# A change to a kernel

A Trainium2 kernel in raw Bass. Each change is traced through the code before it is run; then its result is given, and at the end why.

## The inputs

From the reference program:

~~~python
kernel_name = 'mk_xattn_ffn_d1_seqx_r2_d8b2bf'
~~~

The reference program's inputs, by name, type and shape:

~~~text
x: float32 [8, 512, 512]
ctx_1024: float32 [8, 512, 512]
L0_xattn_Wq: float32 [512, 512]
L0_xattn_bq: float32 [512]
L0_xattn_Wk: float32 [512, 512]
L0_xattn_bk: float32 [512]
L0_xattn_Wv: float32 [512, 512]
L0_xattn_bv: float32 [512]
L0_xattn_Wo: float32 [512, 512]
L0_xattn_bo: float32 [512]
L0_ffn_w1: float32 [2048, 512]
L0_ffn_b1: float32 [2048]
L0_ffn_w2: float32 [512, 2048]
L0_ffn_b2: float32 [512]
~~~

## The kernel

This version passes the check below. Parts that the changes do not touch are left out, as marked.

~~~python
import math
from contextlib import ExitStack
import concourse.bass as bass
from concourse import mybir
ALU = mybir.AluOpType
ACT = mybir.ActivationFunctionType
AX = mybir.AxisListType
F32, F32R, BF16 = mybir.dt.float32, mybir.dt.float32r, mybir.dt.bfloat16
I32, U8, I8 = mybir.dt.int32, mybir.dt.uint8, mybir.dt.int8
BYTES = {F32: 4, F32R: 4, I32: 4, BF16: 2, U8: 1, I8: 1}
P = 128
HALF = 64
# ... lines 13 to 17 left out
class Count:
    def __init__(self, sem):
        self.sem, self.before, self.inside, self.turns = sem, 0, 0, 0
    def loop(self, i, first, each):
        self.each, self.first = each, first
        self.before, self.inside, self.turns = self.before + self.inside - first * each, 0, i * each
    def end(self, trips):
        assert self.inside == self.each, (self.inside, self.each)
        self.before, self.inside, self.turns = self.before + self.each * (self.first + trips), 0, 0
    def link(self, eng, instruction):
        instruction.then_inc(self.sem, 1)
        self.inside += 1
        eng.wait_ge(self.sem, self.turns + (self.before + self.inside))
def build(nc, x, ctx_in, wq, bq, wk, bk, wv, bv, wo, bo, w1, b1, w2, b2, out):
    B, S, D = x.shape
    F = w1.shape[0]
    DK = D // HEADS
    KT = D // P
    HG = P // DK
    TT = S // P
    FT = F // P
    NT = B * TT
# ... lines 40 to 48 stand in the diff
    fill_back = {1: [("O", 1)], 2: [("O", 2)], 3: [("O", 3)]}
    fill_first = {0: [("v", 3), ("k", 1)], 1: [("q", 1)], 2: [("v", 2)], 3: [("K", 2)]}
    small_first = {13: [("Wo", 0), ("Wo", 1)], 14: [("Wo", 2), ("Wo", 3)]}
    fill_next = {7: [("V", 0)], 8: [("V", 1)], 9: [("V", 2)], 10: [("V", 3)], 11: [("K", 0)], 12: [("K", 1)],
                 13: [("Q", 0)], 14: [("Q", 1)]}
    fill_small = {5 + t: [("C", t)] for t in range(TT)} | {9 + t: [("X", t)] for t in range(TT)}
# ... lines 55 to 70 left out
    def batch_uses(b):
        return [use for u in range(UN) for use in small_uses(b, u) + main_uses(b, u)]
    def is_back(u, use):
        return use in fill_back.get(u, [])
    def is_next(u, use):
        return use in fill_next.get(u, []) + fill_small.get(u, [])
    ends = [("o", TT - 1)]
    ALL, SPLIT, GROUPS, OTHERS = "WCXKQkqVvOo", "WCX", "KQkq", "WCXVvOo"
    RING = 2
    HALVES = (range(HG // 2), range(HG // 2, HG))
    ring_uses = ([(None, use) for use in before_loop] + [(b, use) for b in range(B) for use in batch_uses(b)]
                 + [(B, use) for use in ends])
    ring_number = {pair: i for i, pair in enumerate(ring_uses)}
    assert len(ring_number) == len(ring_uses)
    def count(uses, kinds):
        return len([use for use in uses if use[0][0] in kinds])
    def number(kinds, b, use):
        return len([1 for _, (kind, _) in ring_uses[:ring_number[b, use]] if kind[0] in kinds])
    BEFORE_GROUPS = count(before_loop, GROUPS)
    BEFORE_OTHERS = count(before_loop, OTHERS)
    ALL_OTHERS = len([1 for _, (kind, _) in ring_uses if kind[0] in OTHERS])
    def ring_place(b, use):
        return (ring_number[b, use] - len(before_loop)) % RING
    with ExitStack() as stack:
        def sem(name):
            return stack.enter_context(nc.semaphore(name))
        start = (nc.sbuf_base + 31) // 32 * 32
        at = [start]
        def sb(name, shape, dt, where=None):
            size = (math.prod(shape[1:]) * BYTES[dt] + 31) // 32 * 32
            here = at[0] if where is None else where
            if where is None:
                at[0] += size
            return nc.alloc_sbuf_tensor_at(name, shape, dt, offset=here)
        ident = sb("ident", [P, P], F32)
# ... lines 106 to 108 left out
        bq_c, bq_s, bk_c = (sb(n, [P, KT], F32) for n in ("bq_c", "bq_s", "bk_c"))
# ... lines 110 to 116 left out
        W, WT_at = {}, {}
        for n in "qkvo":
            WT_at[n] = at[0]
            W[n] = [sb(f"W{n}T_{part}", [P, KT, D], F32R) for part in ("hi", "lo")]
        xT_at = at[0]
        xT = [sb(f"xT_{part}", [P, KT, S], F32R) for part in ("hi", "lo")]
        cT = [sb(f"cT_{part}", [P, KT, S], F32R) for part in ("hi", "lo")]
# ... lines 124 to 127 left out
        vN = sb("v", [P, 2, TT, D], F32)
        probs = sb("probs", [P, 4, HG, P], F32)
        pT = sb("pT", [P, 3, HG * P], F32)
        attn_at = at[0]
        aT = [sb(f"aT_{part}", [P, KT, S], F32R) for part in ("hi", "lo")]
# ... lines 133 to 138 left out
        neg_max = sb("neg_max", [P, 4, HG], F32)
        row_sum = sb("row_sum", [P, 4, HG], F32)
        recip = sb("recip", [P, 4, HG], F32)
        stats6 = sb("stats6", [P, TT, 6], F32)
        mean_var = sb("mean_var", [P, TT, 2], F32)
        rs_v = sb("rs_v", [P, TT], F32)
        rs_y = sb("rs_y", [P, TT], I32)
        rs_t = sb("rs_t", [P, TT], F32)
        rs_mh = sb("rs_mh", [P, TT], F32)
# ... lines 148 to 211 left out
        W2_FREE = kept_places.index(x_nat_at + 2 * D * 4) // STAYS
# ... lines 213 to 215 left out
        x1_res = sb("x1_res", [P, 2, TT, D], F32, spare_at)
        ORDER = [B - 1] + list(range(B - 1))
        banks = stack.enter_context(nc.psum_tensor("banks", [P, 8, 512], F32))
        score_bank = [banks[:, h, :] for h in range(HG)]
# ... lines 220 to 226 stand in the diff
            return (banks_67 + banks_45)[number] if number < TT else banks_67[number % 2]
        def sum_bank(k, t):
            return banks[:, k % 2 * TT + t, :]
        LAST_TILES = 5
        W2_PARTS, W2_AHEAD = KT * FT // 4, 4
        h_dram = nc.dram_tensor("h_groups", (B - 1, FT // 4, P, max(GROUP), S), F32, kind="Internal").ap()
        x1_dram = nc.dram_tensor("x1_rows", (NT, P, D), F32, kind="Internal").ap()
        w_in = {n: sem(f"w_in_{n}") for n in "qkvo"}
        small_in = sem("small_in")
        bv_in, bo_in = sem("bv_in"), sem("bo_in")
        x_in = sem("x_in")
        c_in = sem("c_in")
        res_in = [sem(f"res_in{t}") for t in range(TT)]
        x1_out = [sem(f"x1_out{t}") for t in range(TT)]
        ident_zero = sem("ident_zero")
# ... lines 242 to 252 stand in the diff
        band_ready = sem("band_ready")
        max_ready = sem("max_ready")
        exps_ready = sem("exps_ready")
        recip_ready = sem("recip_ready")
# ... lines 257 to 273 left out
        x1_res_in = [[sem(f"x1_res_in{i}_{t}") for t in range(TT)] for i in range(2)]
# ... lines 275 to 290 left out
        h_back = [[sem(f"h_back{g}_{q}") for q in range(QT)] for g in range(2)]
# ... lines 292 to 302 left out
        def _(sp):
            def load_wrapping(dst, b, signal):
                sp.dma_start(dst[0:HALF], x_rows(b, S - HALF, HALF)).then_inc(signal, 16)
                sp.dma_start(dst[HALF:P], x_rows(b, 0, HALF)).then_inc(signal, 16)
            def x_rows(b, first, n):
                return x[bass.ds(b, 1), first:first + n, :].rearrange("b r d -> (b r) d")
            def c_rows(b, t):
                return ctx_in[bass.ds(b, 1), t * P:(t + 1) * P, :].rearrange("b r d -> (b r) d")
            def load_x(b):
                load_wrapping(x_nat[:, 0, :], b, x_in)
                sp.dma_start(x_nat[:, 1:TT, :],
                             x[bass.ds(b, 1), HALF:S - HALF, :].rearrange("b (t p) d -> p (b t) d", p=P)
                             ).then_inc(x_in, 16)
# ... lines 316 to 322 left out
                    sp.dma_start(res[:, t, :], x_rows(b, t * P - HALF, P)).then_inc(res_in[t], 16)
            def store_x1(b, t):
                sp.wait_ge(x1_ready, b * TT + (t + 1))
# ... lines 326 to 337 stand in the diff
            sp.dma_start(bo_row[:, :], bo.partition_broadcast(P)).then_inc(bo_in, 16)
            for t in range(TT):
                load_res(0, t)
# ... lines 341 to 350 left out
            def batch(b, first, last):
                if b < KT:
                    load_w2_rows(b)
                if not first:
# ... lines 355 to 365 left out
                if last:
# ... lines 367 to 369 left out
                    sp.wait_ge(work_ready, number(ALL, b, ("Q", KT - 1)) + 1)
                    sp.dma_start(w2_nat[:, :, :], w2.rearrange("(m p) f -> p m f", p=P)).then_inc(w2_in, 16)
                elif b + 2 < B:
                    sp.wait_ge(work_ready, number(ALL, b, ("X", TT - 1)) + 1)
                    load_x(b + 2)
                    load_c(b + 2)
            sp.wait_ge(work_ready, before_loop.index(("X", TT - 1)) + 1)
            load_x(1)
# ... lines 378 to 382 left out
            with nc.allow_non_contiguous_dma(reason="2560 biases, once"):
# ... lines 384 to 433 left out
        def _(pool):
            own = Count(pool_own)
            pool.memset(three_halves[:, :], 1.5)
            pool.memset(ident[:, :], 0.0).then_inc(ident_zero, 1)
            pool.wait_ge(ident_zero, 1)
            own.link(pool, pool.affine_select(out=ident[:, :], in_=ident[:, :], compare_op=ALU.not_equal, fill=1.0,
                                              base=0, pattern=[[-1, P]], channel_multiplier=1))
            pool.tensor_copy(ident_b[:, :], ident[:, :]).then_inc(ident_ready, 1)
            own.link(pool, pool.memset(below[:, :], 1.0))
            own.link(pool, pool.affine_select(out=below[:, :], in_=below[:, :], compare_op=ALU.is_gt, fill=0.0,
                                              base=0, pattern=[[-1, P]], channel_multiplier=1))
            own.link(pool, pool.memset(outside[:, :], 1.0))
            own.link(pool, pool.affine_select(out=outside[0:HALF, :], in_=outside[0:HALF, :], compare_op=ALU.is_gt,
                                              fill=0.0, base=0, pattern=[[-1, P]], channel_multiplier=1))
            own.link(pool, pool.affine_select(out=outside[HALF:P, :], in_=outside[HALF:P, :], compare_op=ALU.is_ge,
                                              fill=0.0, base=-HALF, pattern=[[1, P]], channel_multiplier=-1))
            own.link(pool, pool.memset(sides_T[:, :, :], 1.0))
            own.link(pool, pool.affine_select(out=sides_T[:, 0, :], in_=sides_T[:, 0, :], compare_op=ALU.is_ge,
                                              fill=0.0, base=0, pattern=[[-1, P]], channel_multiplier=1))
            own.link(pool, pool.affine_select(out=sides_T[:, 1, :], in_=sides_T[:, 1, :], compare_op=ALU.is_gt,
                                              fill=0.0, base=0, pattern=[[1, P]], channel_multiplier=-1))
            pool.memset(far[:, :], FAR).then_inc(masks_ready, 1)
# ... lines 456 to 474 stand in the diff
                                                  mean_var[:, t, 0:1].to_broadcast([P, D]), ALU.subtract))
                pool.tensor_tensor(x_nat[:, t, :], x_nat[:, t, :], y[:, t:t + 1].to_broadcast([P, D]), ALU.mult
                                   ).then_inc(x_normed, 1)
            def second_side(b, u):
                pool.wait_ge(pT_ready, b * UN + (u + 1))
                pool.tensor_tensor(pT[:, 2, :].rearrange("p (h q) -> p h q", h=HG),
                                   pT[:, 0, :].rearrange("p (h q) -> p h q", h=HG),
                                   sides_T[:, 1, :].unsqueeze(1).to_broadcast([P, HG, P]), ALU.mult).then_inc(pT_second, 1)
            def normalise(b, u):
# ... lines 484 to 486 left out
                pool.tensor_tensor(probs[:, r, :, :], probs[:, r, :, :],
                                   recip[:, r, :].unsqueeze(2).to_broadcast([P, HG, P]), ALU.mult
                                   ).then_inc(probs_ready, 1)
            def batch(b, first, last):
                for u in range(UN):
# ... lines 492 to 495 left out
                    elif not last:
# ... lines 497 to 499 left out
                    if not last:
                        if u in (5, 6):
                            newton(b + 1, u - 5)
                        if 7 <= u < 7 + TT:
# ... lines 504 to 511 stand in the diff
            for b in range(1, B - 1):
                batch(b, False, False)
            batch(B - 1, False, True)
# ... lines 515 to 524 left out
        def _(pe):
            def three(bank, lhs, rhs, steps, ready, wait_for_last=None):
                n = 0
                for s in steps:
                    if wait_for_last is not None and s == steps[-1]:
                        wait_for_last()
                    (lh, ll), (rh, rl) = lhs(s), rhs(s)
                    for a, c in ((lh, rh), (lh, rl), (ll, rh)):
                        mm = pe.matmul(bank, a, c, start=(n == 0), stop=(n == 3 * len(steps) - 1))
                        n += 1
                mm.then_inc(ready, 1)
            def pair(two, *index):
                return tuple(part[index] for part in two)
# ... lines 538 to 540 left out
            def emptied(i):
                b, use = ring_uses[i]
                kinds, signal = ((GROUPS, groups_done) if use[0] in GROUPS else ("T", w1_placed) if use[0] == "T"
                                 else (OTHERS, work_done))
# ... lines 545 to 555 stand in the diff
                        tr = pe.transpose(bank[:, cut(m)], w_nat[kind[1]][:, m, cut(i)], ident[:, :])
                    tr.then_inc(work_ready, 1)
                elif kind in "CX":
                    if kind == "X":
                        pe.wait_ge(x_normed, b * TT + (i + 1))
                    else:
                        pe.wait_ge(c_in, b * 16 + 16)
                    for k in range(KT):
                        src = c_nat[:, i, cut(k)] if kind == "C" else x_nat[:, i, cut(k)]
                        tr = pe.transpose(bank[:, cut(k)], src, ident[:, :])
                    tr.then_inc(work_ready, 1)
# ... lines 567 to 577 stand in the diff
                    pe.wait_ge(w1_bf16, i + 1)
                    for k in range(KT):
                        tr = pe.transpose(bank.bitcast(BF16)[:, cut(k)], w1_b[:, cut(k)], ident_b[:, :])
                    tr.then_inc(w1_turned, 1)
                else:
                    three(bank, lambda c: pair(aT, every, c, cut(i)),
                          lambda c: pair(W["o"], every, c, every), range(KT), work_ready,
                          lambda: pe.wait_ge(attn_lo, b * UN + (UN - TT + i + 1)))
            def scores(b, p):
                c, j = divmod(2 * p, TT)
                if j == 0:
                    if c >= 2:
                        pe.wait_ge(groups_done, number(GROUPS, b, ("Q", c)) + 1)
                    elif b == 0 and c == 1:
                        pe.wait_ge(groups_done, number(GROUPS, b, ("q", c)) + 1)
                    elif b == 0:
                        pe.wait_ge(groups_done, BEFORE_GROUPS)
                    else:
                        pe.wait_ge(groups_done, number(GROUPS, b - 1, ("Q", c)) + 1)
                if not (isinstance(b, int) and b == 0 and p == 0):
                    pe.wait_ge(exps_ready, b * UN // 2 + p)
                for n in range(2):
                    for h in range(HG):
# ... lines 601 to 610 left out
            def turn_probs(b, u):
                pe.wait_ge(probs_ready, b * UN + (u + 1))
                if not (isinstance(b, int) and b == 0 and u == 0):
                    pe.wait_ge(pT_first, b * UN + u)
                for h in range(HG):
                    tr = pe.transpose(turn_bank[:, cut(h)], probs[:, u % 4, h, :], ident[:, :])
                tr.then_inc(turned_ready, 1)
            def values(b, u, parity):
                c, j = divmod(u, TT)
                if isinstance(b, int) and b == 0:
                    if u in (0, 2):
                        pe.wait_ge(work_done, number(OTHERS, 0, ("v", 3 - u // 2)) + 1)
                elif u == 0:
                    pe.wait_ge(work_done, number(OTHERS, b - 1, ("V", TT - 1)) + 1)
                if not (isinstance(b, int) and b == 0 and u == 0):
                    pe.wait_ge(attn_lo, b * UN + u)
                for i, t, signal in ((0, (j - 1) % TT, pT_first), (1, j, pT_second)):
                    pe.wait_ge(signal, b * UN + (u + 1))
                    for h in range(HG):
                        first = c * P + h * DK
                        mm = pe.matmul(value_bank[h * DK:(h + 1) * DK, :], vN[:, parity, t, first:first + DK],
                                       pT[:, 1 + i, cut(h)], start=(i == 0), stop=(i == 1), tile_position=(0, h * DK))
                mm.then_inc(values_ready, 1)
            def turn_tile(src, place, bank, number, widened, turned):
                pe.wait_ge(widened, number + 1)
                for k in range(4):
                    tr = pe.transpose(bank.bitcast(BF16)[:, cut(k)], src[:, place, cut(k)], ident_b[:, :])
# ... lines 638 to 644 left out
                    pe.wait_ge(w2_placed, number - 1)
                turn_tile(wb, number % 2, banks_45[number % 2], number, w2_bf16, w2_turned)
            def idle_products(n, bank, rows=W["o"][0]):
                for _ in range(n):
# ... lines 649 to 663 stand in the diff
                def fill_work(u, use):
                    i = ring_number[b, use]
                    if i >= len(before_loop) + RING:
                        emptied(i - RING)
                    shift = -1 if is_back(u, use) else 1 if is_next(u, use) else 0
                    work(use, work_bank[ring_place(b, use)], b + shift,
                         (parity + shift) % 2, (lambda uses: None) if use[0] == "v" else seen)
                for u in range(UN):
                    if u % 2 == 0:
                        if u + 2 < UN:
# ... lines 674 to 679 stand in the diff
                        emptied(n - RING)
                        idle_products(6, work_bank[(n - len(before_loop)) % RING])
                    for use in small_uses(b, u) + main_uses(b, u):
                        fill_work(u, use)
# ... lines 684 to 688 left out
            for use in ends:
                emptied(ring_number[B, use] - RING)
                work(use, work_bank[ring_place(B, use)], B - 1, 1, None)
            for n in range(W2_AHEAD):
                turn_w2(n)
                idle_products(4 if n < W2_AHEAD - 1 else 14, banks[:, 0, :])
            pe.wait_ge(work_done, ALL_OTHERS)
            pe.wait_ge(w2_placed, W2_AHEAD)
            pe.wait_ge(w1_placed, FT)
            for t in range(TT):
                turn_x(t)
                if t % 2 == 1:
                    idle_products(3, banks[:, 0, :], w1T)
            def first_product(n):
                pe.wait_ge(x_placed, n * TT + TT)
                for f in range(FT):
                    if n * FT + f >= 4:
                        pe.wait_ge(acc1_taken, n * FT + (f - 3))
                    for k in range(KT):
                        mm = pe.matmul(banks[:, f % 4, :], w1T[:, k, cut(f)], xqT[:, k, cut(n % 2, S)],
# ... lines 709 to 717 left out
            def turn_row(i):
                pe.wait_ge(wide_ready, i + 1)
                for m in range(KT):
                    tr = pe.transpose(banks[:, 4 + i, cut(m)], wide[:, m, :], ident[:, :])
                tr.then_inc(row_turned, 1)
            turn_row(0)
            idle_products(14, banks[:, 6, :], w2T)
# ... lines 725 to 746 left out
        def _(act):
            def hi_part(dst, src, bias=None, scale=1.0):
                return act.activation(dst, src, ACT.Identity, bias=0.0 if bias is None else bias, scale=scale)
            def place_of(use, two):
                kind, i = use
                return {"X": xT, "C": cT}[kind][two][:, :, i * P:(i + 1) * P]
            def take_hi(use, ready, bank):
# ... lines 754 to 760 stand in the diff
                kind, i = use
                group, bias = (k_group, bk_c) if kind in "Kk" else (q_group, bq_s)
# ... lines 763 to 769 stand in the diff
                for h in heads:
                    act.wait_ge(max_ready, b * UN * HG // 2 + (p * HG + h + 1))
                    for n in range(2):
                        r = (2 * p + n) % 4
                        last = act.activation(probs[:, r, h, :], score_bank[h][:, n * 2 * P:n * 2 * P + P], ACT.Exp,
                                              scale=-1.0, bias=neg_max[:, r, h:h + 1], accum_out=row_sum[:, r, h:h + 1])
                if heads[-1] == HG - 1:
                    last.then_inc(exps_ready, 1)
            def take_turned(b, u):
                if not (isinstance(b, int) and b == 0 and u == 0):
                    act.wait_ge(values_ready, b * UN + u)
                act.wait_ge(turned_ready, b * UN + (u + 1))
                act.copy(pT[:, 0, :], turn_bank).then_inc(pT_ready, 1)
            def attn_high(b, u):
                c, j = divmod(u, TT)
                act.wait_ge(values_ready, b * UN + (u + 1))
                hi_part(aT[0][:, c, j * P:(j + 1) * P], value_bank).then_inc(attn_hi, 1)
            def to_bf16(dst, src, number, ring, rounded, widened, turned):
# ... lines 788 to 790 left out
                act.copy(dst[:, number % ring, :], src[:, number % ring, :]).then_inc(widened, 1)
            def w1_widen(n):
# ... lines 793 to 795 left out
                act.copy(w1_b[:, :], w1_8[:, :]).then_inc(w1_bf16, 1)
            def w1_place(n, bank):
                act.wait_ge(w1_turned, n + 1)
                act.copy(w1T[:, :, n * P:(n + 1) * P],
                         bank.bitcast(BF16)[:, 0:4 * P].rearrange("p (k n) -> p k n", k=4)).then_inc(w1_placed, 1)
            def x_place(i, t):
                act.wait_ge(x_turned, i * TT + (t + 1))
# ... lines 803 to 819 stand in the diff
                    for use in small_uses(b, u):
                        take_hi(use, number(ALL, b, use), work_bank[ring_place(b, use)])
                    after = (b, u // 2 + 1) if u + 2 < UN else None if last else (b + 1, 0)
                    if after:
                        exps(*after, HALVES[u % 2])
                    for use in main_uses(b, u):
                        if use[0] in GROUPS:
                            c = use[1] + (KT if is_next(u, use) else 0)
                            take_group(use, number(ALL, b, use), work_bank[ring_place(b, use)],
# ... lines 829 to 838 left out
            own = Count(act_own)
            act.wait_ge(w2_in, 16)
            act.wait_ge(w2_steps, 1)
            def w2_round(n):
                m, g = divmod(n, FT // 4)
                own.link(act, act.activation(w8[:, n % 2, :], w2_nat[:, m, g * 512:(g + 1) * 512], ACT.Identity,
                                             scale=inv_w2[:, m:m + 1]))
                if n >= 2:
                    act.wait_ge(w2_turned, n - 1)
                act.copy(wb[:, n % 2, :], w8[:, n % 2, :]).then_inc(w2_bf16, 1)
            def w2_place(n):
                m, g = divmod(n, FT // 4)
                act.wait_ge(w2_turned, n + 1)
                act.copy(w2T[:, 4 * g:4 * g + 4, m * P:(m + 1) * P],
# ... lines 853 to 863 left out
            def first_pass(n):
                for t in range(TT):
                    part = W2_AHEAD + n * FT // 4 + t
                    if n < B - 1:
                        to_bf16(xqb, xq8, n * TT + (TT + t), TT, x_int8, x_bf16, x_turned)
                    if part < W2_PARTS:
                        w2_round(part)
                    if n < B - 1:
                        x_place(n + 1, t)
                    if part < W2_PARTS:
                        w2_place(part)
# ... lines 875 to 877 left out
            def hidden(k):
                for f in range(FT):
# ... lines 880 to 883 left out
                    elif k == 0:
# ... lines 885 to 891 left out
                    act.activation(h8[:, f % 4, :], tile, ACT.Relu, bias=h_bias[:, f:f + 1],
                                   scale=h_scale[:, f:f + 1]).then_inc(h8_ready, 1)
# ... lines 894 to 896 left out
        def _(dve):
            own = Count(dve_own)
            def link(instruction):
                own.link(dve, instruction)
            def carry_waits(site):
                dve.memset(spare[:, site:site + 1], 0.0)
            def as_f32(ap):
                return ap.bitcast(F32)
            def lo_part(dst, src, hi, bias=None):
                if bias is None:
                    return dve.tensor_tensor(dst, src, as_f32(hi), ALU.subtract)
                return dve.scalar_tensor_tensor(out=dst, in0=src, scalar=bias, in1=as_f32(hi),
                                                op0=ALU.add, op1=ALU.subtract)
            def root_guess(v, y, mh):
                dve.tensor_scalar(y, v.bitcast(I32), -0.5, 1597463007.0, ALU.mult, ALU.add)
                return dve.tensor_scalar(mh, v, -0.5, None, ALU.mult)
            def inverse_root(v, y, mh, t):
                link(root_guess(v, y, mh))
                yf = y.bitcast(F32)
                for _ in range(4):
                    link(dve.tensor_tensor(t, yf, yf, ALU.mult))
                    link(dve.tensor_tensor(t, t, mh, ALU.mult))
                    link(dve.scalar_tensor_tensor(out=yf, in0=t, scalar=1.5, in1=yf, op0=ALU.add, op1=ALU.mult))
            def x_stats(b, t):
                if t == 0:
                    dve.wait_ge(x_in, b * 48 + 48)
                last = dve.bn_stats(stats6[:, t, :], x_nat[:, t, :])
                if t < TT - 1:
                    return
                if not (isinstance(b, int) and b == 0):
                    dve.wait_ge(x_normed, b * TT)
                link(last)
                carry_waits(0)
                for t in range(TT):
# ... lines 931 to 948 stand in the diff
                    cols = slice(i * P, (i + 1) * P)
                    lo_part(two[1][:, :, cols], bank.rearrange("p (k n) -> p k n", k=KT), two[0][:, :, cols]
                            ).then_inc(work_done, 1)
                elif kind in "Vv":
                    dve.tensor_tensor(vN[:, parity, i, :], bank, bv_row[:, :], ALU.add).then_inc(work_done, 1)
                else:
                    dve.wait_ge(res_biased, b * TT + (i + 1))
                    carry_waits(1 + UN + 2 * i)
                    tile = res[:, i, :]
                    dve.tensor_tensor_reduce(tile, bank, tile, 1.0, -LARGE, ALU.add, ALU.max,
                                             res_max[:, i:i + 1]).then_inc(work_done, 1)
            def row_stats(i, done):
                dve.wait_ge(work_done, done + 1)
# ... lines 962 to 964 left out
            def band(b, p, heads):
                j, r = 2 * p % TT, 2 * p % 4
                if heads[0] == 0:
                    dve.wait_ge(scores_ready, b * UN // 2 + (p + 1))
                carry_waits(1 + 2 * p + (heads[0] > 0))
                for h in heads:
                    four = score_bank[h].rearrange("p (n i k) -> p n i k", n=2, i=2)
                    last = dve.copy_predicated(four[:, :, 0, :], below[:, :].bitcast(I32).unsqueeze(1).to_broadcast([P, 2, P]),
                                               four[:, :, 1, :])
                    if j != 0:
                        last.then_inc(band_ready, 1)
                if j == 0:
                    link(last)
                    carry_waits(0)
                    for h in heads:
                        dve.copy_predicated(score_bank[h][:, 0:P], outside[:, :].bitcast(I32),
                                            far[:, :].to_broadcast([P, P])).then_inc(band_ready, 1)
                for h in heads:
                    dve.wait_ge(band_ready, b * UN * HG // 2 + (p * HG + h + 1))
                    four = score_bank[h].rearrange("p (n i k) -> p n i k", n=2, i=2)
                    dve.tensor_reduce(neg_max[:, r:r + 2, h], four[:, :, 0, :], AX.X, ALU.min).then_inc(max_ready, 1)
# ... lines 986 to 989 left out
            def first_side(b, u):
                dve.wait_ge(pT_ready, b * UN + (u + 1))
                dve.tensor_tensor(pT[:, 1, :].rearrange("p (h q) -> p h q", h=HG),
                                  turn_bank.rearrange("p (h q) -> p h q", h=HG),
                                  sides_T[:, 0, :].unsqueeze(1).to_broadcast([P, HG, P]), ALU.mult).then_inc(pT_first, 1)
# ... lines 995 to 999 left out
            def w2_half(m, i):
                dve.wait_ge(w2_rows_in, 16 * (m + 1))
                dve.tensor_reduce(am2_halves[:, m, i:i + 1], w2_rows[:, i * (F // 2):(i + 1) * (F // 2)], AX.X, ALU.max,
                                  apply_absolute_value=True).then_inc(w2_halves, 1)
            def w2_scales():
                dve.wait_ge(w2_halves, 2 * KT)
                link(dve.tensor_reduce(am2[:, :], am2_halves[:, :, :], AX.X, ALU.max))
                link(dve.tensor_scalar(s_w2[:, :], am2[:, :], Q_EPS, 1.0 / 127.0, ALU.max, ALU.mult))
                dve.reciprocal(inv_w2[:, :], s_w2[:, :]).then_inc(w2_steps, 1)
            def w1_stats(n):
                two = slice(n, n + 2)
                dve.wait_ge(w1_in, 16 * (n // 4 + 1))
                link(dve.tensor_reduce(am1[:, two], w1_nat[:, n % 4:n % 4 + 2, :], AX.X, ALU.max, apply_absolute_value=True))
                link(dve.tensor_scalar(s_w1[:, two], am1[:, two], Q_EPS, 1.0 / 127.0, ALU.max, ALU.mult))
                link(dve.reciprocal(inv_w1[:, two], s_w1[:, two]))
            def w1_round(n):
                if n > 0:
# ... lines 1017 to 1041 stand in the diff
                link(dve.tensor_copy(x1_mean_var[:, bass.ds(b * TT, TT), :], res_mv[:, :, :]))
            stats_slots = {0: [0], 2: [1], 5: [2], 6: [3]}
            def batch(b, parity, first, last):
                def take_from(u, use):
                    shift = -1 if is_back(u, use) else 1 if is_next(u, use) else 0
                    take(use, number(SPLIT, b, use), number(ALL, b, use), work_bank[ring_place(b, use)],
                         b + shift, (parity + shift) % 2)
                for u in range(UN):
                    after = ((b, u // 2 + 1) if u + 2 < UN else None if last else (b + 1, 0))
                    if after:
                        band(*after, HALVES[u % 2])
                    if u > 0:
                        attn_low(b, u - 1)
                    elif not first:
# ... lines 1056 to 1061 left out
                    if u in (0, 4) and not last:
                        x_stats(b + 1, u // 2)
                        x_stats(b + 1, u // 2 + 1)
                    for use in main_uses(b, u):
                        if use[0] in OTHERS:
                            take_from(u, use)
                    if not first:
                        for i in stats_slots.get(u, ()):
                            row_stats(i, number(OTHERS, b if i else b - 1, ("O", i)))
                    if last and u in (UN - 2, UN - 1):
                        row_stats(u - (UN - 2), number(OTHERS, b, ("o", u - (UN - 2))))
# ... lines 1073 to 1080 left out
                    if u == 12 and not first:
# ... lines 1082 to 1087 left out
            row_stats(TT - 2, number(OTHERS, B - 1, ("o", TT - 2)))
            for use in ends:
                take(use, None, number(ALL, B, use), work_bank[ring_place(B, use)], B - 1, 1)
                row_stats(use[1], number(OTHERS, B, use))
            keep_stats(B - 1)
            link(dve.tensor_scalar(n_v[:, :], x1_mean_var[:, :, 1], LN_EPS, None, ALU.add))
            inverse_root(n_v[:, :], n_y[:, :], n_a[:, :], n_t[:, :])
            n_r = n_y[:, :].bitcast(F32)
            link(dve.tensor_tensor(n_t[:, :], x1_max[:, :], x1_mean_var[:, :, 0], ALU.subtract))
            link(dve.tensor_tensor(n_t[:, :], n_t[:, :], n_r, ALU.mult))
            dve.tensor_reduce(g_xmax, n_t[:, :], AX.X, ALU.max).then_inc(xmax_ready, 1)
            dve.wait_ge(xmax_all, 1)
            link(dve.tensor_scalar(s_in, g_xall, Q_EPS, 1.0 / 255.0, ALU.max, ALU.mult))
            link(dve.reciprocal(inv_in, s_in))
            link(dve.tensor_scalar(n_a[:, :], n_r, inv_in, None, ALU.mult))
            def x_round(i, t):
# ... lines 1104 to 1106 left out
                col = i * TT + t
                dve.tensor_scalar(xq8[:, t, :], x1_in[:, t, :], x1_mean_var[:, bass.ds(col, 1), 0],
                                  n_a[:, bass.ds(col, 1)], ALU.subtract, ALU.mult).then_inc(x_int8, 1)
# ... lines 1110 to 1115 left out
            def first_product(n):
                for f in range(FT):
# ... lines 1118 to 1121 left out
                    if i < stay:
# ... lines 1123 to 1126 left out
                        elif n == W2_FREE and f == 0:
# ... lines 1128 to 1165 left out
            dve.tensor_reduce(g_hmax, acc_top[:, :], AX.X, ALU.max).then_inc(hmax_ready, 1)
# ... lines 1167 to 1170 left out
            dve.tensor_scalar(h_bias[:, :], b1q[:, :], inv_h, None, ALU.mult).then_inc(h_steps, 1)
# ... lines 1172 to 1176 left out
            def scale_row():
                dve.tensor_scalar(scale2_row[:, :], banks[:, 4, :], s_h, None, ALU.mult).then_inc(rows_ready, 1)
            def b2_to_row():
                dve.wait_ge(row_turned, 2)
                dve.tensor_copy(b2_row[:, :], banks[:, 5, :]).then_inc(rows_ready, 1)
# ... lines 1182 to 1186 left out
            def scaled(k, t):
# ... lines 1188 to 1193 left out
                dve.tensor_tensor(y_out[:, t, :], sum_bank(k, t), scale2_row[:, :], ALU.mult).then_inc(scaled_ready, 1)
# ... lines 1195 to 1243 left out
~~~

## The check

Each version is built for the chip and then run in the instruction-level simulator with its race detector on. The run must end, and the outputs must be finite and agree with the reference within bounds. A version can fail by a data race, a semaphore race, a deadlock, NaN or inf, wrong values, a read of memory that it has not written, or a refusal by the build. The simulator fills memory that was never written with NaN and refuses most reads of bytes that still belong to an earlier tile. The race detector takes semaphore waits and drains, with what follows from them, as order. Queue order serves between TensorE's matmuls and transposes, except in the row-tile case below; on another engine it does not order a compute instruction's write after an earlier compute instruction's read, whatever the distance. It also counts as data races, when nothing orders them, two engines on one PSUM bank and 32-partition quadrant, reads included; two matmuls from different row tiles of one tiling mode into one bank and quadrant; and two Pool instructions in which different Q7 cores both read or both write the same 16 partitions, the cores being counted from each operand's start partition. A wait on an engine's compute instruction covers its earlier compute instructions. Most reads of SBUF or PSUM bytes last written under another tensor's name are refused, padding included.

## Change 1, to the kernel above

~~~diff
--- before.py
+++ after.py
@@ -40,9 +40,10 @@
     UN = KT * TT
     SCALE = 1.0 / math.sqrt(DK)
     assert (S, D, HG, TT) == (512, 512, 4, 4)
-    before_loop = ([("Wk", k) for k in range(KT)] + [("C", t) for t in range(TT)] + [("K", 0)]
-                   + [("Wq", k) for k in range(KT)] + [("X", t) for t in range(TT)] + [("Q", 0)]
-                   + [("Wv", k) for k in range(KT)] + [("V", 0), ("V", 1)])
+    before_loop = ([("Wk", k) for k in range(KT)] + [("C", t) for t in range(TT)] + [("Gq", k) for k in range(KT)]
+                   + [("K", 0)] + [("X", t) for t in range(TT)] + [("Gv", k) for k in range(KT)] + [("Q", 0)]
+                   + [("V", 0), ("V", 1)])
+    early_banks = [0, 1, 2, 3, 6, 7, 4, 5, 0, 1, 2, 3, 6, 7, 4, 5, 0, 1, 2, 3, 6, 7, 4, 5]
     fill = {0: [("K", 2)], 4: [("K", 3)], 5: [("Q", 2)], 6: [("Q", 3)], UN - 1: [("O", 0)]}
     fill_last = {0: [("K", 2)], 5: [("Q", 2)], 8: [("K", 3)], 9: [("Q", 3)],
                  13: [("o", 0)], 14: [("o", 1)], 15: [("o", 2)]}
@@ -220,7 +221,8 @@
         turn_bank = banks[:, 4, :]
         value_bank = banks[:, 5, 0:P]
         work_bank = [banks[:, i, :] for i in (6, 7)]
-        early_bank = [banks[:, i, :] for i in (6, 7, 4, 5)]
+        def early_bank(n):
+            return banks[:, early_banks[n], :]
         banks_67 = [banks[:, i, :] for i in (6, 7)]
         banks_45 = [banks[:, i, :] for i in (4, 5)]
         def x_bank(number):
@@ -242,11 +244,11 @@
         ident_ready = sem("ident_ready")
         masks_ready = sem("masks_ready")
         x_vars = sem("x_vars")
-        roots_ready = sem("roots_ready")
         x_normed = sem("x_normed")
         work_ready = sem("work_ready")
         work_hi = sem("work_hi")
         work_done = sem("work_done")
+        g_copied, g_low = sem("g_copied"), sem("g_low")
         groups_done = sem("groups_done")
         bq_scaled = sem("bq_scaled")
         scores_ready = sem("scores_ready")
@@ -326,12 +328,9 @@
                 sp.dma_start(x1_dram[bass.ds(b * TT + t, 1), :, :].rearrange("n p d -> p (n d)"),
                              res[:, t, :]).then_inc(x1_out[t], 16)
             sp.dma_start(w_nat["k"][:, :, :], wk.rearrange("(m p) d -> p m d", p=P)).then_inc(w_in["k"], 16)
+            load_x(0)
             load_c(0)
-            load_x(0)
             sp.dma_start(w_nat["q"][:, :, :], wq.rearrange("(m p) d -> p m d", p=P)).then_inc(w_in["q"], 16)
-            with nc.allow_non_contiguous_dma(reason="512 biases, once"):
-                for col, vec in ((bq_c, bq), (bk_c, bk)):
-                    sp.dma_start(col[:, :], vec.rearrange("(c p) -> p c", p=P)).then_inc(small_in, 16)
             sp.dma_start(w_nat["v"][:, :, :], wv.rearrange("(m p) d -> p m d", p=P)).then_inc(w_in["v"], 16)
             sp.dma_start(bv_row[:, :], bv.partition_broadcast(P)).then_inc(bv_in, 16)
             sp.dma_start(w_nat["o"][:, :, :], wo.rearrange("(m p) d -> p m d", p=P)).then_inc(w_in["o"], 16)
@@ -456,19 +455,15 @@
             def add_bias(b, t):
                 pool.wait_ge(res_in[t], b * 32 + 32 if t == 0 else b * 16 + 16)
                 pool.tensor_tensor(res[:, t, :], res[:, t, :], bo_row[:, :], ALU.add).then_inc(res_biased, 1)
-            def newton(b, part, ready=None):
+            def newton(b, part):
                 y, t = rs_y[:, :].bitcast(F32), rs_t[:, :]
                 if part == 0:
-                    pool.wait_ge(x_vars, b + 1)
+                    pool.wait_ge(x_vars, b)
                 for n in range(2):
                     own.link(pool, pool.tensor_tensor(t, y, y, ALU.mult))
                     own.link(pool, pool.tensor_tensor(t, t, rs_mh[:, :], ALU.mult))
                     own.link(pool, pool.tensor_tensor(t, t, three_halves[:, :], ALU.add))
-                    last = pool.tensor_tensor(y, y, t, ALU.mult)
-                    if ready is None or n == 0:
-                        own.link(pool, last)
-                    else:
-                        last.then_inc(ready, 1)
+                    own.link(pool, pool.tensor_tensor(y, y, t, ALU.mult))
             def x_norm(t):
                 y = rs_y[:, :].bitcast(F32)
                 own.link(pool, pool.tensor_tensor(x_nat[:, t, :], x_nat[:, t, :],
@@ -504,8 +499,13 @@
                             x_norm(u - 7)
                     if UN - TT <= u:
                         add_bias(b, u - (UN - TT))
-            newton(0, 0)
-            newton(0, 1, roots_ready)
+            def g_lows(n, k):
+                pool.wait_ge(g_copied, "qv".index(n) * KT + (k + 1))
+                hi, lo = (part[:, k, :] for part in W[n])
+                pool.tensor_tensor(lo, vN[:, 1, k, :], hi.bitcast(F32), ALU.subtract).then_inc(g_low, 1)
+            for n in "qv":
+                for k in range(KT):
+                    g_lows(n, k)
             normalise(0, 0)
             pool.wait_ge(bo_in, 16)
             batch(0, True, False)
@@ -545,11 +545,12 @@
                 pe.wait_ge(signal, number(kinds, b, use) + 1)
             def emptied_early(n):
                 use = before_loop[n]
-                kinds, signal = (GROUPS, groups_done) if use[0] in GROUPS else (OTHERS, work_done)
+                kinds, signal = ((GROUPS, groups_done) if use[0] in GROUPS else ("G", g_copied) if use[0][0] == "G"
+                                 else (OTHERS, work_done))
                 pe.wait_ge(signal, count(before_loop[:n], kinds) + 1)
             def work(use, bank, b, parity, seen):
                 kind, i = use
-                if kind[0] == "W":
+                if kind[0] in "WG":
                     if i == 0:
                         pe.wait_ge(w_in[kind[1]], 16)
                     for m in range(KT):
@@ -567,11 +568,14 @@
                 elif kind in GROUPS:
                     src = cT if kind in "Kk" else xT
                     if i == 0:
-                        seen([("C" if kind == "K" else "X", TT - 1), ("W" + kind.lower(), KT - 1)])
+                        seen([("C" if kind == "K" else "X", TT - 1)])
+                        if kind == "Q":
+                            pe.wait_ge(g_low, KT)
                     three(bank, lambda k: pair(W[kind.lower()], every, k, cut(i)),
                           lambda k: pair(src, every, k, every), range(KT), work_ready)
                 elif kind in "Vv":
-                    seen([("C", i), ("Wv", KT - 1)])
+                    seen([("C", i)])
+                    pe.wait_ge(g_low, 2 * KT)
                     three(bank, lambda k: pair(cT, every, k, cut(i)),
                           lambda k: pair(W["v"], every, k, every), range(KT), work_ready)
                 elif kind == "T":
@@ -649,15 +653,23 @@
                     pe.matmul(bank, rows[:, 0, 0:P], rows[:, 1, 0:512], start=True, stop=True)
             def seen_before(uses):
                 pe.wait_ge(work_done, max(count(before_loop[:before_loop.index(v)], OTHERS) for v in uses) + 1)
+            def idle_turns(n, bank):
+                for _ in range(n):
+                    pe.matmul(bank, ident[:, :], ident[:, :], start=True, stop=True)
             pe.wait_ge(ident_ready, 1)
+            idle_turns(12, banks[:, 5, 0:P])
             for n, use in enumerate(before_loop):
-                if n >= 4:
-                    emptied_early(n - 4)
-                work(use, early_bank[n % 4], 0, 0, seen_before)
-                if use == ("Wv", KT - 1):
+                if use == ("C", 0):
+                    idle_turns(10, banks[:, 5, 0:P])
+                if n >= 8:
+                    emptied_early(n - 8)
+                if use == ("Gq", 0):
+                    idle_turns(3, early_bank(n)[:, 0:P])
+                work(use, early_bank(n), 0, 0, seen_before)
+                if use == ("Q", 0):
+                    pe.wait_ge(work_done, count(before_loop[:before_loop.index(("V", 0))], OTHERS))
+                    pe.wait_ge(g_copied, 2 * KT)
                     scores(0, 0)
-            pe.wait_ge(work_done, BEFORE_OTHERS)
-            pe.wait_ge(groups_done, BEFORE_GROUPS)
             def batch(b, parity, first, last):
                 def seen(uses):
                     pe.wait_ge(work_done, number(OTHERS, b, uses[0]) + 1)
@@ -674,6 +686,8 @@
                             scores(b, u // 2 + 1)
                         elif not last:
                             scores(b + 1, 0)
+                    if first and u == 0:
+                        pe.wait_ge(work_done, BEFORE_OTHERS)
                     turn_probs(b, u)
                     if last and not main_uses(b, u):
                         n = min(ring_number[b, use] for v in range(u, UN) for use in main_uses(b, v))
@@ -754,7 +768,12 @@
                 kind, i = use
                 act.wait_ge(work_ready, ready + 1)
                 if kind[0] == "W":
-                    hi_part(W[kind[1]][0][:, i, :], bank, scale=-SCALE if kind == "Wq" else 1.0).then_inc(work_hi, 1)
+                    hi_part(W[kind[1]][0][:, i, :], bank).then_inc(work_hi, 1)
+                elif kind[0] == "G":
+                    hi_part(W[kind[1]][0][:, i, :], bank)
+                    if kind[1] == "v":
+                        act.wait_ge(g_low, i + 1)
+                    act.copy(vN[:, 1, i, :], bank).then_inc(g_copied, 1)
                 else:
                     hi_part(place_of(use, 0), bank.rearrange("p (k n) -> p k n", k=KT)).then_inc(work_hi, 1)
             def take_group(use, ready, bank, scores_done=None):
@@ -763,7 +782,8 @@
                 act.wait_ge(work_ready, ready + 1)
                 if scores_done is not None and scores_done > 0:
                     act.wait_ge(scores_ready, scores_done)
-                act.activation(group[:, i % 2, :], bank, ACT.Identity, bias=bias[:, i:i + 1]).then_inc(groups_done, 1)
+                act.activation(group[:, i % 2, :], bank, ACT.Identity, bias=bias[:, i:i + 1],
+                               scale=1.0 if kind in "Kk" else -SCALE).then_inc(groups_done, 1)
             def exps(b, p, heads):
                 if heads[0] == 0 and not (isinstance(b, int) and b == 0 and p < 2):
                     act.wait_ge(turned_ready, b * UN + (2 * p - 2))
@@ -803,17 +823,21 @@
                 act.copy(xqT[:, :, i % 2 * S + t * P:i % 2 * S + (t + 1) * P],
                          x_bank(i * TT + t).bitcast(BF16)[:, 0:4 * P].rearrange("p (k n) -> p k n", k=4)
                          ).then_inc(x_placed, 1)
+            with nc.allow_non_contiguous_dma(reason="512 biases, once"):
+                for col, vec in ((bk_c, bk), (bq_c, bq)):
+                    act.dma_start(col[:, :], vec.rearrange("(c p) -> p c", p=P)).then_inc(small_in, 16)
             for n, use in enumerate(before_loop):
                 if use == ("K", 0):
                     act.wait_ge(small_in, 32)
                 if use == ("Q", 0):
                     act.wait_ge(bq_scaled, 1)
-                if use[0][0] in SPLIT:
-                    take_hi(use, n, early_bank[n % 4])
+                if use[0][0] in SPLIT + "G":
+                    take_hi(use, n, early_bank(n))
                 elif use[0] in GROUPS:
-                    take_group(use, n, early_bank[n % 4])
+                    take_group(use, n, early_bank(n))
                 if use == ("V", 0):
-                    exps(0, 0, range(HG))
+                    for heads in HALVES:
+                        exps(0, 0, heads)
             def batch(b, first, last):
                 for u in range(UN):
                     take_turned(b, u)
@@ -931,18 +955,15 @@
                     last = dve.bn_aggr(mean_var[:, t, :], stats6[:, t, :])
                 link(last)
                 link(dve.tensor_scalar(rs_v[:, :], mean_var[:, :, 1], LN_EPS, None, ALU.add))
-                root_guess(rs_v[:, :], rs_y[:, :], rs_mh[:, :]).then_inc(x_vars, 1)
+                if not (isinstance(b, int) and b == 0):
+                    root_guess(rs_v[:, :], rs_y[:, :], rs_mh[:, :]).then_inc(x_vars, 1)
             def take(use, number_hi, ready, bank, b, parity):
                 kind, i = use
                 if kind[0] in SPLIT:
                     dve.wait_ge(work_hi, number_hi + 1)
                 else:
                     dve.wait_ge(work_ready, ready + 1)
-                if kind == "Wq":
-                    hi = W["q"][0][:, i, :]
-                    dve.scalar_tensor_tensor(out=W["q"][1][:, i, :], in0=bank, scalar=-SCALE, in1=as_f32(hi),
-                                             op0=ALU.mult, op1=ALU.subtract).then_inc(work_done, 1)
-                elif kind[0] == "W":
+                if kind[0] == "W":
                     lo_part(W[kind[1]][1][:, i, :], bank, W[kind[1]][0][:, i, :]).then_inc(work_done, 1)
                 elif kind in "CX":
                     two = {"X": xT, "C": cT}[kind]
@@ -1017,25 +1038,26 @@
                     dve.wait_ge(w1_bf16, n)
                 dve.tensor_scalar(w1_8[:, :], w1_nat[:, n % 4, :], inv_w1[:, n:n + 1], None, ALU.mult).then_inc(w1_int8, 1)
             for n, use in enumerate(before_loop):
-                if use == ("K", 0):
+                if use == ("C", 0):
                     for t in range(TT):
                         x_stats(0, t)
-                if use == ("X", 0):
-                    dve.wait_ge(roots_ready, 1)
+                if use == ("K", 0):
+                    inverse_root(rs_v[:, :], rs_y[:, :], rs_mh[:, :], rs_t[:, :])
                     for t in range(TT):
                         dve.tensor_scalar(x_nat[:, t, :], x_nat[:, t, :], mean_var[:, t, 0:1],
                                           rs_y[:, t:t + 1].bitcast(F32), ALU.subtract, ALU.mult).then_inc(x_normed, 1)
-                if use == ("Wq", KT - 1):
+                if use == ("X", 0):
                     dve.wait_ge(small_in, 32)
                     dve.tensor_scalar(bq_s[:, :], bq_c[:, :], -SCALE, None, ALU.mult).then_inc(bq_scaled, 1)
                 if use == ("V", 0):
                     dve.wait_ge(masks_ready, 1)
-                    band(0, 0, range(HG))
+                    for heads in HALVES:
+                        band(0, 0, heads)
                     dve.wait_ge(bv_in, 16)
-                if use[0] not in GROUPS:
-                    take(use, count(before_loop[:n], SPLIT), n, early_bank[n % 4], 0, 0)
                 if use == ("V", 1):
                     reciprocal(0, 0)
+                if use[0] not in GROUPS and use[0][0] != "G":
+                    take(use, count(before_loop[:n], SPLIT), n, early_bank(n), 0, 0)
             def keep_stats(b):
                 dve.wait_ge(x1_ready, b * TT + TT)
                 dve.tensor_copy(x1_max[:, bass.ds(b * TT, TT)], res_max[:, :])
~~~

### Trace

Step 1. The hunks in order.
- `before_loop` is reordered. `Wq` and `Wv` become `Gq` and `Gv`, and a 24-entry `early_banks` is added.
- `early_bank` becomes a function over banks 0-7.
- `roots_ready` is dropped; `g_copied` and `g_low` are new.
- SP loads x before ctx, and the two small bias loads leave SP.
- Pool `newton` waits `x_vars >= b`. The opening `newton(0, ..)` calls go, and `g_lows` writes `W["q"]` and `W["v"]` low parts from `vN[:, 1, k, :]`.
- PE: `emptied_early` gets a "G" case, `work` takes "WG", and there are waits on `g_low`, `idle_turns`, distance 8 in place of 4, a moved `scores(0, 0)`, and a wait at u == 0.
- ACT: a "G" branch in `take_hi`, a scale in `take_group`, bias DMAs, `exps` by halves.
- DVE: `x_stats(0)` without the guess, `inverse_root`, `band` by halves, reordered takes.

Step 2. Banks by hand. Indices: Wk 0-3, C 4-7, Gq 8-11, K0 12, X 13-16, Gv 17-20, Q0 21, V0 22, V1 23. Banks: Wk 0,1,2,3; C 6,7,4,5; Gq 0,1,2,3; K0 6; X 7,4,5,0; Gv 1,2,3,6; Q0 7; V0 4; V1 5. Each reuse is at distance 8, which matches `emptied_early(n - 8)`. Middle trip n = 16 (X3, bank 0): use 8 is Gq0, so PE waits `g_copied >= 1`. Both ACT reads of that bank precede that increment on ACT, and a wait covers earlier instructions. For n = 20 (bank 6), use 12 is K0: `groups_done >= 1`. For n = 23, use 15 is X2: `work_done >= 11`, which counts Wk 4, C 4, X 3. These reuses are ordered.

Step 3. Idle writes. `idle_turns(12, banks[:, 5, 0:P])` and the ten before C0 write bank 5, which is next used by C3, also on PE, with no reader before that. The three before Gq0 write bank 0 after `emptied_early(0)`, `work_done >= 1`; DVE reached that after `work_hi`, so the ACT read is covered as well. `ident` is complete by `ident_ready`.

Step 4. Does the G split race on `vN[:, 1]`? ACT does `hi_part`, then `act.copy(vN[:, 1, i, :], bank).then_inc(g_copied, 1)`. Pool waits `g_copied` at 1..4 for q and 5..8 for v, subtracts, and increments `g_low`. For Gv_i ACT first waits `g_low >= i + 1`, so Pool has read the q copy in that slot. PE waits `g_low >= 4` before Q0 and 8 before V0. No cycle arises: Pool needs only ACT copies, and those need only PE turns. Pool operands are SBUF only, so the rule that GpSimd cannot access PSUM is kept.

Step 5. Roots. DVE now does the whole `inverse_root` at K0, linked at every step, before the `x_normed` work. `x_vars` is incremented only for b >= 1, so `newton(1, ..)` waiting for 1 is matched by `x_stats(1, ..)`. The removed `roots_ready` wait has no printed user left.

Step 6. Scale. `group = -SCALE * bank + bq_s` with `bq_s = -SCALE * bq` equals the earlier product with scaled Wq. ACT waits `bq_scaled` before Q0, and DVE computes it at X0 after `small_in >= 32`. Values agree.

Step 7. Before `scores(0, 0)` PE waits `work_done >= 12` and `g_copied >= 8`; inside, b == 0 and c == 0 gives `groups_done >= BEFORE_GROUPS` = 2. Banks 0-3 (X3, Gv0-2) are then read out. The wait for `BEFORE_OTHERS` (14) now comes before `turn_probs(0, 0)`, which uses bank 4 (V0). It is still ordered.

Step 8. Which counts include the new kind? `work` ends the "WG" branch with `tr.then_inc(work_ready, 1)`, so each of the eight G uses raises `work_ready`. Inside the prologue the waiters use the plain index n: `take_hi(use, n, early_bank(n))`, `take_group(use, n, ..)`, `take(.., n, ..)`. Those are right, and after 24 uses `work_ready` is 24.

Step 9. In the batches the waiters use `number(ALL, b, use)`, with `ALL = "WCXKQkqVvOo"`, which no hunk changes. `number` counts entries with `kind[0] in kinds`, and for "Gq" and "Gv" `kind[0]` is "G", which is not in that string. Before the change the twelve W uses were all in it. Now, of the 24 prologue uses, only 24 - 8 = 16 are counted. For the first ring use of batch 0, `number(ALL, ..)` is 16 and the consumer waits `work_ready >= 17`; PE's increment for it takes the semaphore to 25. Every later count is short by 8 too, as T uses are left out of both sides.

Step 10. Does another wait close it? Take the group uses at u == 0 of batch 0: `fill_first` has ("k", 1), and `fill` has ("K", 2). ACT runs `take_group(use, number(ALL, b, use), work_bank[..])`: `act.wait_ge(work_ready, ready + 1)` is already met at 24. ACT's preceding `take_turned` waits `turned_ready`, which PE increments in `turn_probs`, before `fill_work`. So it says nothing of the products that follow on PE. `scores_done`, where passed, concerns score reads, not this bank; its exact arguments are left out, but no scores wait can count the later `three(...)`. DVE's `take` for ("v", 3) has likewise only `work_ready`, as V is not in SPLIT. ACT or DVE therefore reads bank 6 or 7 while PE writes it, or before. The page on PSUM states that TensorE writing and another engine reading one bank and quadrant at once is a collision, and no semaphore orders the pair.

Step 11. Other users of the short count: SP's `number(ALL, b, ("X", TT - 1)) + 1` before `load_x(b + 2)` is also 8 early, so a DMA may overwrite `x_nat` or `c_nat` under PE's transposes. `emptied` uses GROUPS and OTHERS, which neither hold G nor count its signals, so those stay correct. An early consumer only raises its signals sooner, so no hang is produced. `work_ready` is raised by PE alone in order, so no ambiguous increment exists.

Step 12. Weighing. The prologue holds. The batch waits on `work_ready` are 8 too low from the first ring use, on every schedule, leaving PE's PSUM writes and ACT or DVE reads unordered. Stale products would also give wrong values, but the detector should meet the unordered pair first. The forecast is a data race on banks 6 and 7 in batch 0.

Verdict before the run: it fails with a data race (chance of passing: 4 in 100).

### Result

The version failed with a data race.

~~~text
PsumBankConflict: PSUM bank conflict (core 0): DVE READ(banks) and the earlier PE WRITE(banks) both use PSUM bank 6, partitions 0-31, and nothing orders them: the earlier instruction is PE instruction #185 and engine DVE is only synchronized with PE instructions through #173.
Prior Instruction I-1822 :  PE Matmult out=[dt.float32@banks_set+3072:[[4096, 128], [1, 512]]] in=[dt.float32r@WvT_hi_66_set+1536:[[2048, 128], [1, 512]], dt.float32r@cT_lo_73_set+1920:[[2048, 128], [1, 128]]] start_tensor_calc=False stop_tensor_calc=True tile_size=(128, 128) tile_position=(0, 0)  update:S[work_ready]++1
Current Instruction I-10988 : DVE TensorTensor wait:S[work_ready]>=17 out=[dt.float32@v_76_set+1536:[[4096, 128], [1, 512]]] in=[dt.float32@banks_set+3072:[[4096, 128], [1, 512]], dt.float32@bv_row_56_set:[[512, 128], [1, 512]]] op=AluOpType.add  update:S[work_done]++1
~~~

## Trying a fix

Step 9 found this fault. DVE's `wait:S[work_ready]>=17` is its 16 + 1, but PE's last product for ("v", 3) in bank 6, instruction #185, raises `work_ready` to 25. `ALL` must count the eight G uses; repairing the string also serves ACT, DVE and SP.

~~~diff
--- before.py
+++ after.py
@@ -77,5 +77,5 @@
         return use in fill_next.get(u, []) + fill_small.get(u, [])
     ends = [("o", TT - 1)]
-    ALL, SPLIT, GROUPS, OTHERS = "WCXKQkqVvOo", "WCX", "KQkq", "WCXVvOo"
+    ALL, SPLIT, GROUPS, OTHERS = "WGCXKQkqVvOo", "WCX", "KQkq", "WCXVvOo"
     RING = 2
     HALVES = (range(HG // 2), range(HG // 2, HG))
~~~

With G in `ALL`, `number` gives 24 for the first ring use, so DVE waits for 25, the value that PE's last product reaches; later batch counts rise by 8 as well. `SPLIT`, `GROUPS` and `OTHERS` rightly stay without G, since G raises neither `work_hi`, `groups_done` nor `work_done`. Longer waits count increments that PE does issue, so a deadlock is unlikely. The remaining risk is a second fault behind the first, in left-out waits or buffer reuse. Chance of passing: 85 in 100.

The patched version passed the check.

The run confirms that counting G orders the batch waits, and that the rest of change 1 passes the check; the patched version was not run on a chip. It cures the fault: the wait becomes 25, the product's own increment, and no part of the change is given up. The early ACT and SP waits were not shown failing alone. "`ALL` must count" is too strong: a separate string for the `work_ready` waits would also do.

## Why change 1 failed

The deciding rule, from the code, is that a wait must reach the increment of the work it waits for, and a wait computed by `number` does so only if its string holds every kind that increments the semaphore; the message adds the bank conflict. Before the change the W uses that became G were in `ALL`, so count and increments agreed.

A chip could be harmed too (not run): the Trainium skill's PSUM page says a TensorE write and a VectorE read of one bank and quadrant together raise `PSUM_COLLISION` and that the read mostly returns wrong data, and a read before the product would take stale data.

The trace in hindsight. The forecast was right, by the real cause. Step 9 decided it, and the message and the patched version bear it out. Step 10 named the ("v", 3) read on DVE among its pairs.

Two statements are false. The first is in Step 4, "those need only PE turns". The Gv copies also wait `act.wait_ge(g_low, i + 1)`, 1 to 4, met by Pool's q subtractions; the lack of a cycle stands.

The second is in Step 10, which puts ("K", 2) among the group uses at u == 0 of batch 0. `fill_first` gives it at u == 3, and `assert len(ring_number) == len(ring_uses)` allows a use only once in a batch. The argument does not need it.

Step 10 also rested on left-out lines for the u == 0 group uses (`main_uses`) and for "no scores wait can count". In Step 11 the early load into `x_nat` follows from the code, but no message showed it; the patched version lacks it, since its wait uses the same `number(ALL, ..)`. That `c_nat` may be overwritten under the transposes does not follow: by the printed tables ("X", 3) is the eighth counted use after ("C", 3), so the short wait still covers the last transposes of `c_nat`. The bodies of `small_uses` and `main_uses`, on which this count rests, are left out.

To carry over. When uses in a counted list get a new kind letter but still increment the old semaphore, check every string of kinds from which waits on that semaphore are computed, and compare the first wait after the renamed uses with the increments made by then.
